# A change to a kernel

A Trainium2 kernel in Tile. Each change is traced through the code before it is run; then its result is given, and at the end why.

## The kernel

This version passes the check below. Parts that the changes do not touch are left out, as marked.

~~~python
from contextlib import ExitStack, contextmanager, nullcontext
from itertools import chain
import concourse.bass as bass
import concourse.tile as tile
from concourse import mybir
from concourse.bass import IndirectOffsetOnAxis, ds
from concourse.masks import make_identity
from concourse._compat import with_exitstack
# ... lines 9 to 14 stand in the diff
PSUM = bass.MemoryType.PSUM
DRAM = bass.MemoryType.DRAM
P = 128
N = 3125
NT = 25
NP = NT * P
LAST = N - (NT - 1) * P
D = 256
E = 50000
EP, EF = 125, 400
GC = 4
NG = (E + NT * (GC * P - 1)) // (GC * P)
NC = NG * GC
NULL_ROW = NP - 1
FG = -(-E // (GC * P))
CH = FG * GC
SG = 7
SC = SG * GC
NS = FG // SG
R = 16
NB = 8
HEADS = 4
HW = 65
NEG = -1.0e30
LN_EPS = 1e-5
AWAY = 1.0e4
NE8 = 8
REG = 3328
GS = 128
MG = 56
FRONT = CH * P - E
SLACK = 700
def rows_of(t):
    return P if t < NT - 1 else LAST
class Net:
    acc_tiles = NT
    def __init__(self, ctx, tc, ins, out, x):
        self.ctx, self.tc, self.nc, self.ins, self.out = ctx, tc, tc.nc, ins, out
        nc = self.nc
        self.keep = ctx.enter_context(tc.tile_pool(name="keep", bufs=1))
        self.scratch(ctx)
        self.banks(ctx)
        self.dram = ctx.enter_context(tc.tile_pool(name="dram", bufs=1, space=DRAM))
# ... lines 58 to 62 left out
        iota_i = keep.tile([P, P], I32, name="iota_i")
        nc.gpsimd.iota(iota_i, pattern=[[1, P]], base=0, channel_multiplier=0)
# ... lines 65 to 67 left out
        nc.gpsimd.iota(iota_c, pattern=[[1, 1]], base=0, channel_multiplier=1)
# ... lines 69 to 77 left out
    def banks(self, ctx):
        self.psum = ctx.enter_context(self.tc.tile_pool(name="psum", bufs=2, space=PSUM))
    def scratch(self, ctx):
        self.wts = ctx.enter_context(self.tc.tile_pool(name="wts", bufs=2))
        self.work = ctx.enter_context(self.tc.tile_pool(name="work", bufs=2))
# ... lines 83 to 101 left out
    def bank(self, tag="mm", bufs=4):
        return self.psum.tile([P, 512], F32, name=tag, tag=tag, bufs=bufs)
    def load_square(self, name, cols=D):
# ... lines 105 to 128 left out
        ps = self.bank("tr", 2)
# ... lines 130 to 134 left out
    def sort_edges(self):
        nc, tc, keep = self.nc, self.tc, self.keep
        self.src_i = keep.tile([P, NC], I32, name="src_i")
# ... lines 138 to 142 left out
        with tc.tile_pool(name="sort", bufs=1) as sp:
# ... lines 144 to 158 left out
            nc.vector.tensor_scalar(ti, raw["dst"], 7, None, op0=ALU.logical_shift_right)
            nc.vector.tensor_copy(bk, ti)
            tl = sp.tile([EP, EF], I32, name="tl")
            nc.vector.tensor_scalar(tl, raw["dst"], P - 1, None, op0=ALU.bitwise_and)
            nc.vector.tensor_copy(rec[:, :, 1], tl)
            nc.vector.tensor_copy(rec[:, :, 0], raw["src"])
            nc.vector.tensor_copy(rec[:, :, 2], wraw)
            etf = sp.tile([EP, EF], F32, name="etf")
            nc.vector.tensor_copy(etf, raw["edge_type_16"])
# ... lines 168 to 188 left out
            gs = sp.tile([P, NT], I32, name="gs")
# ... lines 190 to 196 left out
            base = sp.tile([P, NT], F32, name="base")
# ... lines 198 to 254 left out
    def onehot(self, c, weighted=False):
# ... lines 256 to 265 left out
    def segment_sum(self, table, width, idx, acc, weighted=False):
        nc = self.nc
        nc.gpsimd.memset(acc, 0.0)
        uses = []
        for g in range(NG):
            b = self.bucket(g, uses)
            ga = self.edge.tile([P, GC, width], F32, name="ga", bufs=4)
            ps = self.bank()
            for j in range(GC):
                c = g * GC + j
                self.gather(ga[:, j, :], table, idx, c)
                oh = self.onehot(c, weighted)
                nc.tensor.matmul(ps[:, :width], oh, ga[:, j, :], start=(j == 0), stop=(j == GC - 1))
            a = acc[:, ds(b, 1), :]
            uses.append(nc.vector.tensor_add(a, a, ps[:, None, :width]).ins)
    def sage(self):
        nc, tc, work = self.nc, self.tc, self.work
        W = D + 1
        t1 = self.dram.tile([NP, W], F32, name="sage_t1")
        t2 = self.dram.tile([NP, W], F32, name="sage_t2")
        mv, rs = self.stats(self.x)
        with tc.tile_pool(name="sage", bufs=1) as pool, tc.tile_pool(name="edge0", bufs=2) as self.edge:
            acc = pool.tile([P, self.acc_tiles, W], F32, name="acc")
# ... lines 289 to 329 left out
    def load_columns(self, name, chunks, size=P):
        nc = self.nc
        a = self.ins[name]
        rows = self.work.tile([chunks, size], F32, name="colrows", tag=f"colrows{size}", bufs=2)
        nc.sync.dma_start(out=rows, in_=bass.AP(tensor=a.tensor, offset=a.offset, ap=[[size, chunks], [1, size]]))
        ps = self.bank("tr", 2)
        nc.tensor.transpose(ps[:size, :chunks], rows, self.ident[:chunks, :chunks])
        cols = self.wts.tile([size, chunks], F32, name="cols", tag=f"cols{size}_{chunks}", bufs=2)
# ... lines 338 to 344 left out
        ps = self.bank()
# ... lines 346 to 354 left out
        nc, work = self.nc, self.work
# ... lines 356 to 391 left out
    def normalize(self, gamma=None, beta=None, keep=None):
        nc = self.nc
        src = self.x
        mv, rs = self.stats(src)
        if gamma is not None:
            for t in range(NT):
                self.normal(keep[:, t, :], src[:, t, :], mv, rs, t)
            src = keep
# ... lines 400 to 416 left out
    def moe(self, layer):
# ... lines 418 to 420 left out
        NE, H = 8, 512
        HC = H // P
        with tc.tile_pool(name="moe", bufs=1) as pool, tc.tile_pool(name="moe2", bufs=2) as pool2:
# ... lines 424 to 491 left out
        table = self.dram.tile([NP * R, D], F32, name="rel_table")
        wide = table.rearrange("(n r) d -> n (r d)", r=R)
        with tc.tile_pool(name="rel", bufs=1) as pool, tc.tile_pool(name="rel2", bufs=2) as pool2:
# ... lines 495 to 520 left out
        with tc.tile_pool(name="relacc", bufs=1) as pool, tc.tile_pool(name="edge1", bufs=2) as self.edge:
            acc = pool.tile([P, self.acc_tiles, D], F32, name="acc")
# ... lines 523 to 534 left out
    def switch(self):
        nc, tc, work = self.nc, self.tc, self.work
        pre = "L1_ffn_"
        NE, F = 8, 1024
# ... lines 539 to 543 left out
        with tc.tile_pool(name="sw", bufs=1) as pool:
            zero = pool.tile([P, D], F32, name="zero")
            nc.vector.memset(zero, 0.0)
            top, low = (pool.tile([P, D], F32, name=n) for n in ("top", "low"))
# ... lines 548 to 551 left out
            with tc.tile_pool(name="swx", bufs=1) as xpool:
# ... lines 553 to 613 left out
            with tc.tile_pool(name="sw2", bufs=2) as pool2:
# ... lines 615 to 622 left out
                    rows = pool2.tile([P, CT, D], F32, name="rows")
# ... lines 624 to 693 left out
    def gat_table(self, wx, table, state, pool2):
        nc = self.nc
        W = HEADS * HW
# ... lines 697 to 708 left out
    def gat_edges(self, table, state, acc):
        nc, H = self.nc, HEADS
        W = H * HW
# ... lines 712 to 806 left out
    def gat2(self):
        nc, tc = self.nc, self.tc
        W = HEADS * HW
        table = self.dram.tile([NP, W], F32, name="gat_table2")
        self.normalize()
        with tc.tile_pool(name="gat", bufs=1) as pool, tc.tile_pool(name="gat_2", bufs=2) as pool2:
# ... lines 813 to 822 left out
            acc = pool.tile([P, NT, W], F32, name="acc")
            self.gat_table(wx, table, state, pool2)
            with tc.tile_pool(name="edge2", bufs=2) as self.edge:
# ... lines 826 to 830 left out
    def gat3(self):
        nc, tc = self.nc, self.tc
        W = HEADS * HW
        self.normalize()
        with tc.tile_pool(name="gat", bufs=1) as pool, tc.tile_pool(name="gat_2", bufs=2) as pool2:
# ... lines 836 to 838 left out
            acc = pool.tile([P, NT, W], F32, name="acc")
            for layer in (1, 2):
                pre = "L3_gnn_"
                table = self.dram.tile([NP, W], F32, name=f"gat_table3_{layer}")
# ... lines 843 to 849 left out
                with tc.tile_pool(name="edge3", bufs=2) as self.edge:
# ... lines 851 to 867 left out
        ps = self.bank()
# ... lines 869 to 872 left out
    def shared_experts(self):
        nc, tc, work = self.nc, self.tc, self.work
# ... lines 875 to 886 left out
        with tc.tile_pool(name="se", bufs=1) as pool, tc.tile_pool(name="se2", bufs=2) as pool2:
# ... lines 888 to 906 left out
            for n0 in range(0, NP, 512):
# ... lines 908 to 921 left out
                for t in range(n0 // P, (n0 + n) // P):
# ... lines 923 to 925 left out
                    pt = self.bank("tr", 2)
# ... lines 927 to 947 left out
def spread_node(edges):
    return N * (max(0, edges) / E) ** 2
def closed_before(g):
    return int(max(0.0, spread_node(g * GC * P - FRONT - SLACK) - 0.01)) // P
def open_up_to(g):
    return min(NT, int(spread_node((g + 1) * GC * P - FRONT + SLACK) + 0.01) // P + 1) if g >= 0 else 0
UP = range(FG)
DOWN = range(FG - 1, -1, -1)
CLOSES = {
# ... lines 957 to 962 stand in the diff
LASTS = {ts[0]: ts for ts in [range(1)] + [range(t, t + BLOCK) for t in range(1, NT, BLOCK)]}
class SortedNet(Net):
    acc_tiles = NT + 1
# ... lines 966 to 969 left out
    def bank(self, tag="mm", bufs=None):
        return self.psum.tile([P, 512], F32, name=tag, tag=tag, bufs=self.ring[tag])
# ... lines 972 to 974 left out
    def transposed(self):
        with self.tc.tile_pool(name="feat", bufs=1) as pool:
            self.nT = pool.tile([P, 2, NP], F32, name="nT")
            yield
        self.nT = None
    @contextmanager
    def stage(self, **ring):
        self.ring = ring or {"mm": 4, "tr": 2, "wide": 2}
        with ExitStack() as ctx:
            super().banks(ctx)
            super().scratch(ctx)
            yield
        self.wts = self.work = self.psum = None
    def run(self):
# ... lines 989 to 995 stand in the diff
                    self.moe(0, build)
                with self.transposed(), self.stage():
                    self.relation_table()
            with self.tc.tile_pool(name="sw", bufs=2) as pool:
                load = self.switch_weights(pool)
                with self.transposed(), self.stage(**edges):
                    self.relation_edges()
                with self.stage():
                    self.switch_experts(pool, load)
        with self.stage():
            self.gat2()
        with self.stage():
            self.moe(2)
        with self.stage(mm=3, tr=2, wide=1, aux=2):
            self.gat3()
    def serve(self):
        for _ in range(2 if len(self.queue) < 2 else 4):
            if self.queue and next(self.queue[0], self) is self:
                self.queue.pop(0)
    def follow(self, active, made=()):
        for a in list(active):
            if next(a, active) is active:
                active.remove(a)
# ... lines 1019 to 1037 stand in the diff
    def save(self, i, values):
        self.nc.sync.dma_start(out=self.saved[i][3], in_=values)
    def restore(self, pool):
        for name, shape, dtype, kept in self.saved[1:]:
            tile_ = pool.tile(shape, dtype, name=name)
            self.nc.sync.dma_start(out=tile_, in_=kept)
            setattr(self, name, tile_)
    def to_chunks(self, out, rows):
        nc = self.nc
        ps = self.bank("wide")
        for j in range(GC):
            nc.tensor.transpose(
                ps[:, j * FG : (j + 1) * FG], rows[:, j * P : (j + 1) * P], self.ident[:FG, :FG]
            )
        self.evacuate(
            out.rearrange("p (g j) -> p j g", j=GC), ps[:, :CH].rearrange("p (j g) -> p j g", j=GC)
        )
    def prepare(self, sp):
        nc, tc, keep = self.nc, self.tc, self.keep
        self.src_i = keep.tile([P, CH], I32, name="src_i")
        self.rel_i = self.typed.tile([P, CH], I32, name="rel_i")
        self.dl = keep.tile([P, CH], F32, name="dl")
        self.ew = self.typed.tile([P, CH], F32, name="ew")
        self.gb = keep.tile([1, FG], I32, name="gb")
        self.gl = keep.tile([1, NS], I32, name="gl")
        self.low = keep.tile([P, FG], F32, name="low")
        self.high = keep.tile([P, FG], F32, name="high")
        self.opens = keep.tile([P, NS], F32, name="opens")
        rows = SC * HEADS
        self.saved = []
        self.saves("at_tile", [P, NT + 1, FG], BF16)
        self.flags_d = self.dram.tile([rows, NS, 3, P + 1], BF16, name="flags_d")
        self.saves("gap", [HEADS, CH + 1], F32)
        self.saves("go_on", [HEADS, CH], F32)
        self.saves("go_back", [HEADS, CH], F32)
        self.chunk_of = keep.tile([SC * HEADS, SC], F32, name="chunk_of")
        self.other = keep.tile([SC * HEADS, SC], F32, name="other")
        self.head_of = keep.tile([SC * HEADS, HEADS], F32, name="head_of")
# ... lines 1076 to 1090 stand in the diff
        slot = sp.tile(shape, I32, name="slot")
        nc.vector.tensor_scalar(slot, dst, P - 1, None, op0=ALU.bitwise_and)
        slotf = sp.tile(shape, F32, name="slotf")
# ... lines 1094 to 1099 stand in the diff
        lowi = sp.tile([FG, 6], I32, name="lowi")
        for k, e in enumerate((0, GC * P - 1)):
            edge, bits, tile_ = (lowi[:, 3 * k + i : 3 * k + i + 1] for i in range(3))
            nc.vector.tensor_scalar(edge, dst[:, e : e + 1], 0, None, op0=ALU.max)
            nc.vector.tensor_scalar(bits, edge, P - 1, None, op0=ALU.bitwise_and)
            nc.vector.tensor_scalar(tile_, edge, 7, None, op0=ALU.logical_shift_right)
            nc.vector.tensor_copy(low[:, 2 * k : 2 * k + 2], lowi[:, 3 * k + 1 : 3 * k + 3])
        for k in range(4):
            nc.vector.tensor_scalar(
                first[:FG, k * FG : (k + 1) * FG], self.ident[:FG, :FG], low[:, k : k + 1], None,
                op0=ALU.mult,
            )
        ps = self.bank("wide")
# ... lines 1113 to 1117 left out
        slots = ps[:, :FG]
        nc.vector.tensor_scalar(self.low, slots, self.iota_col, None, op0=ALU.is_le)
        nc.vector.tensor_scalar(self.high, slots, self.iota_col, None, op0=ALU.is_gt)
        ends = ps[:, 2 * FG : 3 * FG].rearrange("p (s k) -> p s k", k=SG)
# ... lines 1122 to 1142 stand in the diff
        yield
        self.to_chunks(self.rel_i, typf)
        yield
        self.to_chunks(self.ew, wgt)
        yield
        at = sp.tile([P, NT + 1, FG], BF16, name="at")
        for t in range(NT + 1):
            nc.vector.tensor_scalar(at[:, t, :], reach, float(t), None, op0=ALU.is_equal)
# ... lines 1151 to 1153 left out
        ci = sp.tile([rows, SC], I32, name="ci")
        nc.gpsimd.iota(ci, pattern=[[-HEADS, SC]], base=0, channel_multiplier=1)
        cf = sp.tile([rows, SC], F32, name="cf")
        nc.vector.tensor_copy(cf, ci)
        inside = sp.tile([rows, SC], F32, name="inside")
        nc.vector.tensor_scalar(inside, cf, 0.0, None, op0=ALU.is_ge)
        nc.vector.scalar_tensor_tensor(
            self.chunk_of, cf, float(HEADS), inside, op0=ALU.is_lt, op1=ALU.mult
        )
        nc.vector.tensor_scalar(self.other, self.chunk_of, -1.0, -10.0 * NEG, op0=ALU.add, op1=ALU.mult)
# ... lines 1164 to 1167 left out
        nc.vector.tensor_scalar(
            self.head_of, self.iota_row[:rows, :HEADS], hd[:, 0:1], None, op0=ALU.is_equal
        )
        pt = self.bank("tr")
# ... lines 1172 to 1179 stand in the diff
            nc.vector.tensor_scalar(
# ... lines 1181 to 1187 stand in the diff
        yield
        within = sp.tile([HEADS, CH], F32, name="within")
        nc.vector.tensor_tensor(within, ends[0], ends[1], op=ALU.not_equal)
        apart = sp.tile([HEADS, CH + 1], F32, name="apart")
        nc.vector.memset(apart, 1.0)
        nc.vector.tensor_tensor(
            apart[:, 1:CH], ends[0][:, 1:], ends[1][:, : CH - 1], op=ALU.not_equal
        )
        nc.vector.tensor_scalar(apart, apart, NEG, None, op0=ALU.mult)
        self.save(gap, apart)
        yield
        for i, o in ((go_on, 0), (go_back, 1)):
            both = sp.tile([HEADS, CH], F32, name="both", bufs=2)
            nc.vector.scalar_tensor_tensor(
                both, within, NEG, apart[:, o : CH + o], op0=ALU.mult, op1=ALU.add
            )
            self.save(i, both)
        yield
        by_row = sp.tile([rows, NS, P], F32, name="by_row")
        for s in range(NS):
            nc.sync.dma_start(
                out=by_row[:, s, :],
                in_=dst_d[s][:, None, :].to_broadcast([SC, HEADS, P]),
            )
        yield
        flags = sp.tile([rows, NS, P], BF16, name="flags")
        mask = sp.tile([rows, NS, P + 1], BF16, name="mask", bufs=2)
        nc.vector.memset(mask, NEG)
        nc.vector.tensor_tensor(
            flags[:, :, 1:], by_row[:, :, 1:], by_row[:, :, : P - 1], op=ALU.not_equal
        )
        yield
        nc.vector.tensor_scalar(mask[:, :, 1:P], flags[:, :, 1:], NEG, None, op0=ALU.mult)
        nc.sync.dma_start(out=self.flags_d[:, :, 0, :], in_=mask)
        yield
        for i, e in ((1, 0), (2, P - 1)):
            nc.vector.tensor_tensor(
                flags, by_row, by_row[:, :, e : e + 1].to_broadcast([rows, NS, P]), op=ALU.not_equal
            )
            yield
            mask = sp.tile([rows, NS, P + 1], BF16, name="mask", bufs=2)
            nc.vector.memset(mask[:, :, P:], NEG)
            nc.vector.tensor_scalar(mask[:, :, :P], flags, NEG, None, op0=ALU.mult)
            nc.sync.dma_start(out=self.flags_d[:, :, i, :], in_=mask)
            yield
    def bucket(self, g, uses, tiles=None):
        tiles = self.gb if tiles is None else tiles
        with self.tc.issue_after(uses[-2]) if len(uses) > 1 else nullcontext():
            return self.nc.vector.value_load(tiles[0:1, g : g + 1], min_val=0, max_val=NT - 1)
    def onehots(self, g):
        oh = self.edge.tile([P, GC, P], F32, name="oh", bufs=3)
        self.nc.vector.tensor_tensor(
            oh, self.iota_row[:, None, :].to_broadcast([P, GC, P]),
            self.dl[:, g * GC : (g + 1) * GC, None].to_broadcast([P, GC, P]), op=ALU.is_equal,
        )
        return oh
    def add_group(self, acc, b, g, ps, width):
        nc = self.nc
        for mask, t in ((self.low, b), (self.high, b + 1)):
            a = acc[:, ds(t, 1), :].rearrange("p o d -> p (o d)")
            last = nc.vector.scalar_tensor_tensor(
# ... lines 1249 to 1259 stand in the diff
            ps = self.bank()
            if not weighted:
                ohs = self.onehots(g)
            for c in chunks:
                j = c - g * GC
                self.gather(ga[:, j, :], table, idx, c)
                oh = self.onehot(c, True) if weighted else ohs[:, j, :]
                nc.tensor.matmul(
                    ps[:, :width], oh, ga[:, j, :], start=(c == chunks[0]), stop=(c == chunks[-1])
# ... lines 1269 to 1284 stand in the diff
        Q = 5
        t1 = self.dram.tile([NP, W], F32, name="sage_t1")
        t2 = self.dram.tile([NP, W], F32, name="sage_t2")
        with tc.tile_pool(name="sage", bufs=1) as pool, tc.tile_pool(name="edge0", bufs=2) as self.edge:
            acc = pool.tile([P, NT + 1, W], F32, name="acc")
            masks = self.prepare(sp)
            next(masks)
            for q in range(0, NT, Q):
                rows = work.tile([P, Q, W], F32, name="rows_q", bufs=2)
                nc.vector.memset(rows[:, :, D], 1.0)
                self.normal_tiles(work, rows[:, :, :D], self.x, range(q, q + Q))
                self.stored = nc.sync.dma_start(
                    out=t1[q * P : (q + Q) * P, :].rearrange("(t p) d -> p t d", p=P), in_=rows
                ).ins
# ... lines 1299 to 1306 stand in the diff
                    b = self.load_row(f"L0_gnn_b{layer + 1}")
                def close(t):
                    deg = work.tile([P, 1], F32, name="deg", bufs=3)
                    nc.vector.tensor_scalar(deg, acc[:, t, D:], 1.0, None, op0=ALU.max)
                    nc.vector.reciprocal(deg, deg)
                    mean = work.tile([P, D], F32, name="mean", bufs=3)
                    nc.vector.tensor_scalar(mean, acc[:, t, :D], deg, None, op0=ALU.mult)
                    yield
                    pt = self.bank("aux")
                    for k in range(2):
                        nc.tensor.transpose(
                            pt[:, k * P : (k + 1) * P], mean[:, k * P : (k + 1) * P], self.ident
                        )
                    mT = work.tile([P, 2, P], F32, name="mT", bufs=3)
                    nc.scalar.activation(mT, pt[:, : 2 * P].rearrange("p (k n) -> p k n", k=2), AF.Copy)
                    yield
                    ps = self.bank("aux")
                    for k in range(2):
                        nc.tensor.matmul(ps[:, :D], mT[:, k, :], wl[:, k, :], start=(k == 0), stop=False)
                    for k in range(2):
                        nc.tensor.matmul(
                            ps[:, :D], self.nT[:, k, t * P : (t + 1) * P], wr[:, k, :], start=False, stop=False
                        )
                    nc.tensor.matmul(ps[:, :D], self.ones[0:1, :], b, start=False, stop=True)
                    if layer == 1:
                        n = rows_of(t)
                        nc.vector.tensor_add(self.x[:n, t, :], self.x[:n, t, :], ps[:n, :D])
                        return
                    row = work.tile([P, W], F32, name="row", bufs=4)
                    nc.scalar.activation(row[:, :D], ps[:, :D], AF.Relu)
                    nc.scalar.activation(row[:, D:], self.ones[:, 0:1], AF.Copy)
                    nc.sync.dma_start(out=t2[t * P : (t + 1) * P, :], in_=row)
                    yield
                    ps = self.bank("aux")
                    for k in range(2):
                        nc.tensor.transpose(ps[:, k * P : (k + 1) * P], row[:, k * P : (k + 1) * P], self.ident)
# ... lines 1343 to 1349 stand in the diff
        for k in range(2):
            nc.tensor.transpose(ps[:, k * P : (k + 1) * P], src[:, k * P : (k + 1) * P], self.ident)
        nc.scalar.activation(
            self.nT[:, :, t * P : (t + 1) * P], ps[:, : 2 * P].rearrange("p (k n) -> p k n", k=2), AF.Copy
        )
    def clear_slots(self, pool):
# ... lines 1356 to 1365 stand in the diff
            yield
    def normal_tiles(self, pool, out, src, ts):
        nc, n = self.nc, len(ts)
        st = pool.tile([P, n, 6], F32, name="st", tag=f"st{n}", bufs=2)
        mv = pool.tile([P, n, 2], F32, name="mv", tag=f"mv{n}", bufs=2)
        rs = pool.tile([P, n], F32, name="rs", tag=f"rs{n}", bufs=2)
        for i, t in enumerate(ts):
            nc.vector.bn_stats(out=st[:, i, :], in_=src[:, t, :])
# ... lines 1374 to 1376 left out
        for i, t in enumerate(ts):
            nc.vector.tensor_scalar(
                out[:, i, :], src[:, t, :], mv[:, i, 0:1], rs[:, i : i + 1], op0=ALU.subtract, op1=ALU.mult
            )
    def argmax(self, pool, g, rank, n, ne, tag):
# ... lines 1382 to 1385 left out
        nc.vector.tensor_tensor(oh, g, m[:, :, None].to_broadcast([P, n, ne]), op=ALU.is_equal)
        ranks = rank[:, None, :].to_broadcast([P, n, ne])
# ... lines 1388 to 1390 left out
        nc.vector.tensor_tensor(oh, ranks, top[:, :, None].to_broadcast([P, n, ne]), op=ALU.is_equal)
        return m, oh
    def moe(self, layer, build=None):
        nc, tc = self.nc, self.tc
        pre = f"L{layer}_ffn_"
        first = layer == 0
        NE, H = NE8, 512
        HC = H // P
        Q = 5
        W = 2 * H
        with tc.tile_pool(name="moe", bufs=1) as pool, tc.tile_pool(name="moe2", bufs=2) as pool2:
# ... lines 1402 to 1505 left out
            def pick(engine, k, g, most):
# ... lines 1507 to 1509 left out
            def load(g):
# ... lines 1511 to 1543 left out
            def fall(g):
# ... lines 1545 to 1548 left out
                for f in range(HC):
                    last = nc.tensor.matmul(
# ... lines 1551 to 1605 left out
        nc.vector.tensor_scalar(begin, begin, float(GS), None, op0=ALU.mult)
        nc.vector.scalar_tensor_tensor(begin, e, float(REG), begin, op0=ALU.mult, op1=ALU.add)
# ... lines 1608 to 1628 left out
    def relation_weights(self):
        with self.tc.tile_pool(name="rel", bufs=1) as pool:
# ... lines 1631 to 1633 left out
    def mix_relations(self, pool):
# ... lines 1635 to 1637 left out
        for b in range(NB):
            base = pool.tile([P, 2, D], F32, name="basis", bufs=2)
# ... lines 1640 to 1650 left out
    def relation_table(self):
# ... lines 1652 to 1654 left out
        wide = self.rel_table.rearrange("(n r) d -> n (r d)", r=R)
        self.sw_buf = self.dram.tile([NE8 * SLOTS + NP, D], F32, name="switch_buf")
        self.sw_y = self.dram.tile([NE8 * CAP, D], F32, name="switch_y")
        with tc.tile_pool(name="rel2", bufs=2) as pool:
            zero = pool.tile([P, SLOTS * D // P], F32, name="zero", bufs=1)
            nc.vector.memset(zero, 0.0)
            for t in range(NT):
# ... lines 1662 to 1679 left out
                nc.sync.dma_start(out=wide[t * P : (t + 1) * P, :], in_=rel)
            nc.sync.dma_start(out=self.nT_d, in_=self.nT)
    def relation_edges(self):
# ... lines 1683 to 1687 left out
        with tc.tile_pool(name="relacc", bufs=1) as pool, tc.tile_pool(name="edge1", bufs=2) as self.edge:
            acc = pool.tile([P, self.acc_tiles, D], F32, name="acc")
            def close(t):
                ps = self.bank("wide")
                for k in range(2):
                    nc.tensor.matmul(
                        ps[:, :D], self.nT[:, k, t * P : (t + 1) * P], loop[:, k, :], start=(k == 0), stop=False
                    )
                nc.tensor.matmul(ps[:, :D], self.ones[0:1, :], bias, start=False, stop=True)
                yield
                nc.vector.tensor_add(acc[:, t, :], acc[:, t, :], ps[:, :D])
                r = rows_of(t)
# ... lines 1700 to 1705 stand in the diff
        nc, tc = self.nc, self.tc
        pre = "L1_ffn_"
        NE = NE8
        wg = pool.tile([P, 2, NE], F32, name="wg")
# ... lines 1710 to 1712 left out
        nc.vector.tensor_scalar(rank, self.iota_row[:, :NE], -1.0, float(NE), op0=ALU.mult, op1=ALU.add)
# ... lines 1714 to 1716 left out
        nc.vector.tensor_scalar(
            tok, self.iota_row[:, :NT], float(P), float(NE * SLOTS), op0=ALU.mult, op1=ALU.add
        )
        nc.vector.tensor_scalar(tok, tok, self.iota_col, None, op0=ALU.add)
        base = pool.tile([P, NE], F32, name="base")
        nc.vector.tensor_scalar(base, self.iota_row[:, :NE], float(SLOTS), None, op0=ALU.mult)
        self.sw_prb = self.keep.tile([P, NT], F32, name="sw_prb")
        self.sw_from = self.keep.tile([P, NT], I32, name="sw_from")
# ... lines 1725 to 1791 left out
    def switch_weights(self, pool):
# ... lines 1793 to 1795 left out
        def load(e):
# ... lines 1797 to 1807 left out
    def switch_experts(self, wpool, load):
        nc, tc = self.nc, self.tc
        pre = "L1_ffn_"
        NE, F, S = NE8, 1024, SLOTS
        FC, CT = F // P, S // P
        with tc.tile_pool(name="sw2", bufs=2) as pool2:
# ... lines 1814 to 1817 left out
                rows = pool2.tile([P, CT, D], F32, name="rows")
# ... lines 1819 to 1892 left out
    def table_row(self, wx, table, er, pool, t, src, tags=("tr", "mm")):
        nc = self.nc
        ps = self.bank(tags[0])
# ... lines 1896 to 1900 left out
        ps = self.bank(tags[1])
# ... lines 1902 to 1925 left out
        ps = self.bank("tr")
# ... lines 1927 to 1934 left out
        ps = self.bank("tr")
# ... lines 1936 to 1959 left out
    def gat_weigh(self, s, tiles, carry, erw, er, out):
        nc, edge = self.nc, self.edge
        n = SC * HEADS
        flags = edge.tile([n, 3, P + 1], BF16, name="flags", bufs=2)
# ... lines 1964 to 2024 left out
        ps = self.bank("tr")
# ... lines 2026 to 2034 left out
        left = edge.tile([P, HEADS], F32, name="left", bufs=2)
        nc.vector.tensor_sub(left, fade[:, 0, :], fade[:, 1, :])
        nc.vector.tensor_scalar(left, left, 0.0, None, op0=ALU.min)
        nc.scalar.activation(left, left, AF.Exp)
        nc.vector.tensor_scalar(left, left, -1.0, self.opens[:, s : s + 1], op0=ALU.add, op1=ALU.mult)
        nc.vector.tensor_scalar(left, left, 1.0, None, op0=ALU.add)
# ... lines 2041 to 2071 left out
    def gat_windows(self, er, pool):
        nc = self.nc
        _, shape, dtype, kept = self.saved[0]
# ... lines 2075 to 2084 left out
        parts = pool.tile([P, FG, HEADS, 3], BF16, name="parts", bufs=1)
# ... lines 2086 to 2092 left out
    def gat_edges(self, table, erw, acc, pool, close):
# ... lines 2094 to 2098 left out
        carry, uses, weighed, reached, active, tiles = [first], [], [], [], [], {}
# ... lines 2100 to 2112 left out
        for _ in adding:
# ... lines 2114 to 2130 left out
        low = self.work.tile([P, D], F32, name="low_part", bufs=3)
# ... lines 2132 to 2137 left out
        nc.vector.scalar_tensor_tensor(h, h, 0.0, low, op0=ALU.max, op1=ALU.add)
# ... lines 2139 to 2148 left out
        table = self.dram.tile([NP, D + HEADS], F32, name="gat_table2")
        with tc.tile_pool(name="gat", bufs=1) as pool:
            self.restore(pool)
            acc = pool.tile([P, NT + 1, D + HEADS], F32, name="acc")
# ... lines 2153 to 2167 left out
                def close(t):
                    r = rows_of(t)
                    h = self.gat_tile(acc, t, r)
                    low = self.elu_low(h, r)
                    yield
                    self.elu_add(h, low, t, r)
# ... lines 2174 to 2179 left out
        with tc.tile_pool(name="gat", bufs=1) as pool:
            self.restore(pool)
            acc = pool.tile([P, NT + 1, D + HEADS], F32, name="acc")
# ... lines 2183 to 2213 left out
                def close(t):
                    r = rows_of(t)
                    hid = self.work.tile([P, D], F32, name="hid_row", bufs=3)
                    nc.sync.dma_start(out=hid, in_=hid_d[t * P : (t + 1) * P, :])
                    nc.vector.tensor_add(hid[:r, :], hid[:r, :], bias[1][:r, :])
                    yield
                    h = self.gat_tile(acc, t, r)
                    nc.vector.tensor_add(h, h, hid[:r, :])
                    low = self.elu_low(h, r)
                    yield
                    self.elu_add(h, low, t, r)
                    if t in LASTS:
                        self.queue.append(self.expert_block(experts, LASTS[t]))
# ... lines 2227 to 2232 left out
        def load(name, shape, source, rows=None, **sizes):
# ... lines 2234 to 2258 left out
        w["pick"] = pool.tile([NE, NE, E2], F32, name="se_pick")
        nc.vector.tensor_copy(w["pick"], self.ident[:NE, :NE, None].to_broadcast([NE, NE, E2]))
# ... lines 2261 to 2265 left out
        wide = [P, n, ne]
# ... lines 2267 to 2291 left out
        rows = pool.tile([P, 2, most], F32, name="se_h1", bufs=1).rearrange("p k (n o) -> p (k n o)", o=1)
        rows = rows[:, : n * D].rearrange("p (n d) -> p n d", d=D)
# ... lines 2294 to 2389 left out
def edges_unsorted(tc, ins):
    nc = tc.nc
    F = GC * P
    with tc.tile_pool(name="fit", bufs=1) as pool, tc.tile_pool(name="fit_ps", bufs=1, space=PSUM) as psum:
        dst = ins["dst"]
        raw = pool.tile([FG, F], I32, name="raw")
        head = pool.tile([1, F], I32, name="head")
# ... lines 2397 to 2400 left out
        nc.gpsimd.iota(before_i, pattern=[[1, FG]], base=-1, channel_multiplier=-1)
        before = pool.tile([FG, FG], F32, name="before")
        nc.vector.tensor_copy(before, before_i)
        nc.vector.tensor_scalar(before, before, 0.0, None, op0=ALU.is_equal)
# ... lines 2405 to 2409 left out
        ps = psum.tile([P, 512], F32, name="last")
# ... lines 2411 to 2428 left out
        sums = pool.tile([FG, 2], F32, name="sums")
# ... lines 2430 to 2435 left out
        ps = psum.tile([P, 512], F32, name="count")
# ... lines 2437 to 2443 left out
    head = ctx.enter_context(tc.tile_pool(name="head", bufs=1))
# ... lines 2445 to 2469 left out
~~~

## The check

Each version is built for the chip and then run in the instruction-level simulator with its race detector on. The run must end, and the outputs must be finite and agree with the reference within bounds. A version can fail by a data race, a semaphore race, a deadlock, NaN or inf, wrong values, a read of memory that it has not written, or a refusal by the build. The simulator fills memory that was never written with NaN and refuses most reads of bytes that still belong to an earlier tile. Tile gives a tile its slot at its first write; tiles of one tag take their slots in the order in which the code first writes them, while other ready work may be reordered; a deadlock over slots is found when the kernel is built. The race detector takes semaphore waits and drains, with what follows from them, as order. Queue order serves between TensorE's matmuls and transposes, except in the row-tile case below; on another engine it does not order a compute instruction's write after an earlier compute instruction's read, whatever the distance. It also counts as data races, when nothing orders them, two engines on one PSUM bank and 32-partition quadrant, reads included; two matmuls from different row tiles of one tiling mode into one bank and quadrant; and two Pool instructions in which different Q7 cores both read or both write the same 16 partitions, the cores being counted from each operand's start partition. A wait on an engine's compute instruction covers its earlier compute instructions. Most reads of SBUF or PSUM bytes last written under another tensor's name are refused, padding included.

## Change 1, to the kernel above

~~~diff
--- before.py
+++ after.py
@@ -9,6 +9,7 @@
 F32 = mybir.dt.float32
 I32 = mybir.dt.int32
 BF16 = mybir.dt.bfloat16
+F16 = mybir.dt.float16
 AF = mybir.ActivationFunctionType
 ALU = mybir.AluOpType
 AX = mybir.AxisListType
@@ -957,6 +958,17 @@
     UP: [range(closed_before(g), closed_before(g + 1) if g + 1 < FG else NT) for g in UP],
     DOWN: [range(open_up_to(g) - 1, open_up_to(g - 1) - 1, -1) for g in UP],
 }
+HUB = 2
+SUB = 16
+HG = next(g for g in UP if open_up_to(g) > HUB)
+HUBS = [
+    [
+        g for g in range(HG)
+        if int(max(0.0, spread_node(g * GC * P - FRONT - SLACK) - 0.01)) // SUB <= q
+        and int(spread_node((g + 1) * GC * P - FRONT + SLACK) + 0.01) // SUB >= q
+    ]
+    for q in range(HUB * P // SUB)
+]
 BLOCK = 2
 SLOTS = 512
 CAP = -(-5 * N // (4 * NE8))
@@ -989,7 +1001,7 @@
         edges = {"mm": 4, "tr": 1, "wide": 1, "aux": 2}
         with self.tc.tile_pool(name="relidx", bufs=1) as self.typed:
             with self.tc.tile_pool(name="prep", bufs=1) as sp:
-                with self.transposed(), self.stage(**edges):
+                with self.transposed(), self.stage(mm=3, tr=1, wide=1, aux=1, hub=2):
                     self.sage(sp)
             with self.relation_weights() as build:
                 with self.stage():
@@ -1019,19 +1031,20 @@
         for a in made:
             if next(a, active) is not active:
                 active.append(a)
-    def load_rows(self, pool, name, dtype, fill):
+    def load_rows(self, pool, name, dtype, fill, engine):
         nc = self.nc
         rows = pool.tile([FG, GC * P], dtype, name="rows_" + name)
         head = pool.tile([1, GC * P], dtype, name="head", tag="head", bufs=2)
         a = self.ins[name]
         a = a if len(a.shape) == 1 else a.rearrange("e o -> (e o)")
-        nc.gpsimd.memset(rows[0:1, :FRONT], fill)
+        engine.memset(rows[0:1, :FRONT], fill)
         nc.sync.dma_start(
             out=rows[1:, :], in_=a[GC * P - FRONT :].rearrange("(g f) -> g f", f=GC * P)
         )
         nc.sync.dma_start(out=head, in_=a[: GC * P].rearrange("(o f) -> o f", o=1))
-        nc.gpsimd.tensor_copy(rows[0:1, FRONT:], head[:, : GC * P - FRONT])
-        return rows
+        yield rows
+        engine.tensor_copy(rows[0:1, FRONT:], head[:, : GC * P - FRONT])
+        yield rows
     def saves(self, name, shape, dtype):
         self.saved.append((name, shape, dtype, self.dram.tile(shape, dtype, name=name + "_d")))
         return len(self.saved) - 1
@@ -1076,15 +1089,13 @@
         self.rows_of_head = keep.tile([HEADS, SC * HEADS], F32, name="rows_of_head")
         self.dl_d = self.dram.tile([FG, GC * P], BF16, name="dl_d")
         dst_d = self.dram.tile([NS, SC, P], F32, name="dst_d")
-        src = self.load_rows(sp, "src", I32, 0)
-        dst = self.load_rows(sp, "dst", I32, -1)
+        src, dst = list(
+            zip(self.load_rows(sp, "src", I32, 0, nc.gpsimd), self.load_rows(sp, "dst", I32, -1, nc.gpsimd))
+        )[-1]
         srcf = sp.tile([FG, GC * P], F32, name="srcf")
         nc.gpsimd.tensor_copy(srcf, src)
         self.to_chunks(self.src_i, srcf)
         yield
-        with self.tc.issue_after(self.stored):
-            wgt = self.load_rows(sp, "edge_weight1", F32, 0.0)
-            typ = self.load_rows(sp, "edge_type_16", I32, 0)
         shape = [FG, GC * P]
         dstf = sp.tile(shape, F32, name="dstf")
         nc.vector.tensor_copy(dstf, dst)
@@ -1094,6 +1105,8 @@
         nc.vector.tensor_copy(slotf, slot)
         nc.vector.memset(slotf[0:1, :FRONT], -AWAY)
         self.to_chunks(self.dl, slotf)
+        self.dstc = sp.tile([P, CH], F32, name="dstc")
+        self.to_chunks(self.dstc, dstf)
         first = sp.tile([P, 4 * FG], F32, name="first", tag="square")
         nc.vector.memset(first, 0.0)
         low = sp.tile([FG, 4], F32, name="lowbits")
@@ -1122,21 +1135,28 @@
         nc.vector.tensor_scalar(self.opens, ends[:, :, SG - 1], self.iota_col, None, op0=ALU.is_equal)
         reach = sp.tile([P, FG], F32, name="reach")
         nc.vector.tensor_add(reach, self.high, ps[:, FG : 2 * FG])
-        yield
-        yield from self.gat_masks(sp, dstf, slotf, srcf, wgt, typ, reach, dst_d)
-    def gat_masks(self, sp, dstf, slotf, srcf, wgt, typ, reach, dst_d):
-        nc = self.nc
+        self.by_edge = dstf, slotf, srcf, reach, dst_d
+        yield
+    def gat_masks(self, sp):
+        nc = self.nc
+        dstf, slotf, srcf, reach, dst_d = self.by_edge
         at_tile, gap, go_on, go_back = range(4)
         rows = SC * HEADS
         shape = [FG, GC * P]
-        with self.tc.issue_after(self.stored):
-            nc.sync.dma_start(
-                out=dst_d.rearrange("s c p -> (s c p)").rearrange("(g f) -> g f", g=FG), in_=dstf
-            )
+        loads = [
+            self.load_rows(sp, name, dtype, 0, nc.vector) for name, dtype in (("edge_weight1", F32), ("edge_type_16", I32))
+        ]
+        for load in loads:
+            next(load)
+        nc.sync.dma_start(
+            out=dst_d.rearrange("s c p -> (s c p)").rearrange("(g f) -> g f", g=FG), in_=dstf
+        )
         slotb = sp.tile(shape, BF16, name="slotb")
         nc.vector.tensor_copy(slotb, slotf)
         nc.sync.dma_start(out=self.dl_d[:, :], in_=slotb)
-        yield
+        for _ in range(4):
+            yield
+        wgt, typ = (next(load) for load in loads)
         typf = sp.tile(shape, F32, name="typf")
         nc.vector.tensor_copy(typf, typ)
         nc.vector.scalar_tensor_tensor(typf, srcf, float(R), typf, op0=ALU.mult, op1=ALU.add)
@@ -1172,8 +1192,6 @@
         nc.tensor.transpose(pt[:HEADS, :rows], self.head_of, self.ident[:rows, :rows])
         nc.vector.tensor_copy(self.rows_of_head, pt[:HEADS, :rows])
         yield
-        dstc = sp.tile([P, CH], F32, name="dstc", tag="square")
-        self.to_chunks(dstc, dstf)
         ends = []
         for k, e in enumerate((0, P - 1)):
             pick = sp.tile([P, HEADS], F32, name="pick", bufs=2)
@@ -1181,7 +1199,7 @@
                 pick, self.iota_col.to_broadcast([P, HEADS]), float(e), None, op0=ALU.is_equal
             )
             ps = self.bank("wide")
-            nc.tensor.matmul(ps[:HEADS, :CH], pick, dstc, start=True, stop=True)
+            nc.tensor.matmul(ps[:HEADS, :CH], pick, self.dstc, start=True, stop=True)
             end = sp.tile([HEADS, CH], F32, name=f"end{k}")
             nc.vector.tensor_copy(end, ps[:HEADS, :CH])
             ends.append(end)
@@ -1249,11 +1267,13 @@
                 a, ps[:, :width], mask[:, g : g + 1], a, op0=ALU.mult, op1=ALU.add
             )
         return last.ins
-    def segment_sum(self, table, width, idx, acc, close, weighted=False, aside=None, order=DOWN):
-        nc = self.nc
-        (nc.vector if aside is None else nc.gpsimd).memset(acc, 0.0)
+    def segment_sum(self, table, width, idx, acc, close, weighted=False, aside=None, order=DOWN, skip=0):
+        nc = self.nc
         uses, active, self.queue = [], [], []
+        last = [t for g in range(skip, -1, -1) for t in CLOSES[order][g]] if skip else ()
         for g in order:
+            if g < skip:
+                continue
             b = self.bucket(g, uses)
             chunks = range(max(g * GC, FRONT // P), (g + 1) * GC)
             ga = self.edge.tile([P, GC, width], F32, name="ga", bufs=5)
@@ -1269,16 +1289,18 @@
                 )
             self.added = self.add_group(acc, b, g, ps, width)
             uses.append(self.added)
-            self.follow(active, [close(t) for t in CLOSES[order][g]])
+            self.follow(active, [close(t) for t in CLOSES[order][g]] if g > skip or not skip else ())
             self.serve()
             if aside is not None:
                 next(aside, None)
+                next(aside, None)
+        if skip:
+            for _ in aside:
+                pass
+        self.follow(active, [close(t) for t in last])
         while active or self.queue:
             self.follow(active)
             self.serve()
-        if aside is not None:
-            for _ in aside:
-                pass
     def sage(self, sp):
         nc, tc, work = self.nc, self.tc, self.work
         W = D + 1
@@ -1299,8 +1321,18 @@
                 for i in range(Q):
                     self.turn(rows[:, i, :], q + i)
             next(masks)
-            masks = chain(masks, self.clear_slots(pool))
+            counts, late = ExitStack(), ExitStack()
+            counting = counts.enter_context(tc.tile_pool(name="counting", bufs=1))
+            hub = counting.tile([P, NT, HUB * P], F32, name="hub")
+            def second():
+                yield from self.hub_sum(t2, W, hub, acc)
+                counts.close()
+                masking = late.enter_context(tc.tile_pool(name="masking", bufs=1))
+                yield from self.gat_masks(masking)
+                yield from self.clear_slots(masking)
+            aside = chain(self.count_hub(counting, hub), self.hub_sum(t1, W, hub, acc)), second()
             for layer in range(2):
+                (nc.vector if layer else nc.gpsimd).memset(acc, 0.0)
                 with tc.issue_after(self.stored):
                     wl = self.load_square(f"L0_gnn_W{layer + 1}_l")
                     wr = self.load_square(f"L0_gnn_W{layer + 1}_r")
@@ -1343,7 +1375,74 @@
                     nc.scalar.activation(
                         self.nT[:, :, t * P : (t + 1) * P], ps[:, : 2 * P].rearrange("p (k n) -> p k n", k=2), AF.Copy
                     )
-                self.segment_sum((t1, t2)[layer], W, self.src_i, acc, close, aside=None if layer else masks)
+                self.segment_sum((t1, t2)[layer], W, self.src_i, acc, close, aside=aside[layer], skip=HG)
+            late.close()
+    def count_hub(self, pool, hub):
+        nc, n = self.nc, HG * GC
+        cols = NT * SUB
+        iota = []
+        for name, width, base in (("lo", P, 0), ("key", cols, 1)):
+            i = pool.tile([P, width], I32, name=f"iota_{name}_i", tag="iota_i")
+            nc.gpsimd.iota(i, pattern=[[1, width]], base=base, channel_multiplier=0)
+            f = pool.tile([P, width], F16, name=f"iota_{name}")
+            nc.vector.tensor_copy(f, i)
+            iota.append(f)
+        dst = pool.tile([P, n], I32, name="hub_dst")
+        nc.vector.tensor_copy(dst, self.dstc[:, :n])
+        parts = []
+        for name, of, op, by in (
+            ("hi", self.src_i[:, :n], ALU.logical_shift_right, 7),
+            ("lo", self.src_i[:, :n], ALU.bitwise_and, P - 1),
+            ("sub", dst, ALU.logical_shift_right, SUB.bit_length() - 1),
+            ("low", dst, ALU.bitwise_and, SUB - 1),
+        ):
+            i = pool.tile([P, n], I32, name=f"hub_{name}_i", tag="hub_i")
+            nc.vector.tensor_scalar(i, of, by, None, op0=op)
+            f = pool.tile([P, n], F32, name=f"hub_{name}")
+            nc.vector.tensor_copy(f, i)
+            parts.append(f)
+        hi, lo, sub, low = parts
+        nc.vector.tensor_scalar(hi, hi, float(SUB), 1.0, op0=ALU.mult, op1=ALU.add)
+        nc.vector.tensor_add(low, low, hi)
+        yield
+        for q, gs in enumerate(HUBS):
+            if not gs:
+                nc.gpsimd.memset(hub[:, :, q * SUB : (q + 1) * SUB], 0.0)
+                continue
+            c, m = gs[0] * GC, len(gs) * GC
+            key = pool.tile([P, n], F32, name="hub_key", bufs=2)
+            nc.vector.scalar_tensor_tensor(
+                key[:, :m], sub[:, c : c + m], float(q), low[:, c : c + m], op0=ALU.is_equal, op1=ALU.mult
+            )
+            ps = self.bank("hub")
+            for g in gs:
+                for k in range(g * GC, (g + 1) * GC):
+                    a = pool.tile([P, P], F16, name="hub_a", bufs=4)
+                    b = pool.tile([P, cols], F16, name="hub_b", bufs=4)
+                    nc.vector.tensor_scalar(a, iota[0], lo[:, k : k + 1], None, op0=ALU.is_equal)
+                    nc.vector.tensor_scalar(b, iota[1], key[:, k - c : k - c + 1], None, op0=ALU.is_equal)
+                    nc.tensor.matmul(ps[:, :cols], a, b, start=(k == c), stop=(k == c + m - 1))
+                yield
+            nc.scalar.activation(
+                hub[:, :, q * SUB : (q + 1) * SUB], ps[:, :cols].rearrange("p (h w) -> p h w", w=SUB), AF.Copy
+            )
+    def hub_sum(self, table, width, hub, acc):
+        nc, Q = self.nc, 5
+        sums = [self.bank("hub") for _ in range(HUB)]
+        for q in range(0, NT, Q):
+            rows = self.work.tile([P, Q, width], F32, name="rows_q", bufs=2)
+            nc.sync.dma_start(out=rows, in_=table[q * P : (q + Q) * P, :].rearrange("(t p) d -> p t d", p=P))
+            for i in range(Q):
+                for t, ps in enumerate(sums):
+                    nc.tensor.matmul(
+                        ps[:, :width], hub[:, q + i, t * P : (t + 1) * P], rows[:, i, :],
+                        start=(q + i == 0), stop=(q + i == NT - 1),
+                    )
+                if i % 2:
+                    yield
+        for t, ps in enumerate(sums):
+            nc.vector.tensor_add(acc[:, t, :], acc[:, t, :], ps[:, :width])
+        yield
     def turn(self, src, t):
         nc = self.nc
         ps = self.bank("tr")
@@ -1356,10 +1455,13 @@
         nc = self.nc
         self.slots_d = self.dram.tile([NE8 * REG, D], F32, name="slots_d")
         self.y_d = self.dram.tile([MG * GS, D], F32, name="slot_y_d")
+        zeros = [pool.tile([P, GC * D], F32, name=f"zero{i}") for i in range(2)]
+        for zero in zeros:
+            nc.vector.memset(zero, 0.0)
         for r in range(0, NE8 * REG, GC * P):
-            zero = pool.tile([P, GC * D], F32, name="zero", bufs=1)
+            zero = zeros[r // (GC * P) % 2]
             with self.tc.issue_after(self.added):
-                nc.vector.memset(zero, 0.0)
+                nc.vector.memset(zero[:, 0:1], 0.0)
             nc.sync.dma_start(
                 out=self.slots_d[r : r + GC * P, :].rearrange("(p c) d -> p (c d)", p=P), in_=zero
             )
@@ -1700,6 +1802,7 @@
                 xt = self.x[:r, t, :]
                 nc.vector.scalar_tensor_tensor(xt, acc[:r, t, :], 0.0, xt, op0=ALU.max, op1=ALU.add)
                 self.queue.append(route(t))
+            nc.vector.memset(acc, 0.0)
             route = self.switch_route(pool)
             self.segment_sum(self.rel_table, D, self.rel_i, acc, close, weighted=True, order=UP)
     def switch_route(self, pool):
~~~

### Trace

1. Hunks in order.
 - `F16` is added.
 - Constants `HUB=2`, `SUB=16`, `HG`, `HUBS` are added.
 - The sage stage's PSUM ring becomes mm 3, tr 1, wide 1, aux 1, hub 2.
 - `load_rows` becomes a generator that takes an engine.
 - `prepare` loads only src and dst, keeps `self.dstc`, and ends after its second yield.
 - `gat_masks` takes its own pool and loads weights and types.
 - `segment_sum` gains `skip`, defers some closes, and loses its memset.
 - `sage` gains pools `counting` and `masking`, and runs `count_hub`, `hub_sum`, `gat_masks` and `clear_slots` aside.
 - `clear_slots` has two zero tiles.
 - `relation_edges` does its own memset.

2. PSUM. 3+1+1+1+2 = 8 banks, and the Trainium skill's PSUM page gives 8. Can aux=1 deadlock when several `close` generators are active? Each segment allocates `aux`, writes it and evacuates it before its `yield`, so no generator holds the bank across one. `count_hub` holds one hub bank per q and evacuates it with `nc.scalar.activation`. `hub_sum` holds two and starts only after `count_hub` ends, by `chain`. Closed.

3. `HG`. `open_up_to(g) > 2` needs a spread node of at least 256, so e ≥ 14311, so (g+1)·512+524 ≥ 14311, giving g = 26. n = 104 chunks. For g=25 the upper edge is 13836, node 239, subtile 14. So q=15 has an empty list and takes `nc.gpsimd.memset(hub[...], 0.0)`: every hub column is written. The bounds are monotone in g, so each list is contiguous and the flags `k == c` and `k == c + m - 1` bracket the group.

4. Counting. The key is (src>>7)·16 + (dst&15) + 1, at most 24·16+15+1 = 400, against an iota of 1..400; fp16 holds these exactly. Does padding count? Its dst is -1, whose shift by 4 equals no q, so the key is 0 and matches no column. The result at `[src lo, hi*16+low]` is viewed as `p h w` and lands at `hub[:, hi, q*16+low]`. In `hub_sum`, `hub[:, q+i, t*128:...]` as stationary contracts over the source partition and yields destination rows. The indices agree.

5. Padding rows. The matmul now reads all 3200 table rows, so a NaN times zero would spread. In t1, `normal_tiles` reads all 128 partitions of every x tile, so these bytes were already read by the original; column D is memset to 1. In t2, `row` is written on all partitions from `acc` zeroed by memset and from `nT`. Whether x's padding is finite rests on left-out lines, but no printed line makes it NaN.

6. Skipped groups and closes. `CLOSES[DOWN][26]` closes tile 2, and lower groups close tiles 1 and 0. `last` gathers these and follows them after `for _ in aside`, so tiles 0 and 1 close after `hub_sum` adds into them. In layer 1 the aside also runs to its end. For relation edges skip=0, `last=()`, so the added `follow` only advances active closes. Closed.

7. Generators. `next(masks)` twice reaches `self.by_edge`. `zip` advances both loaders through both yields; two heads fit `bufs=2`. In `gat_masks` both loaders run to `yield rows`, then the copies. `self.dstc` and `self.src_i` are written before `count_hub` reads them. The `iota_i` tag mixes 128 and 400 columns, and each tile is read only over what it wrote. Closed.

8. Pool nesting. `counting` opens above `sage` and `edge0`; `counts.close()` runs with nothing opened above it, then `masking` opens there, and `late.close()` precedes the outer exits. The order is a stack.

9. Zero tiles. `memset(zero[:, 0:1])` touches bytes a previous DMA read; Tile orders that write. The `issue_after(self.added)` names a VectorE instruction already issued. Closed.

10. Space, since `masking` sits above everything live. Does moving the tiles grow the peak? `prep` stays open. Against the original, `head` now exists in both pools (+4096), `dstc` no longer shares tag "square" with `first` (+1568), and the second zero adds 4096: +9760 bytes.

11. The total in bytes per partition, from the printed tiles (x taken as fp32).
 - x 25600, nT 25600, acc 26·257·4 = 26728: 77928.
 - ga 5·4112 = 20560, oh 6144: 104632.
 - work: rows_q 10280, mean 3072, mT 3072, row 4112: 125168.
 - wts: wl and wr 4096, one b row 1024 (sizes inferred from their use): 130288.
 - prep: two rows 4096, heads 4096, srcf/dstf/slot/slotf 8192, dstc 1568, first 1568, reach 392: 150200.
 - masking: two rows 4096, heads 4096, slotb 1024, typf 2048, at 5096, ci/cf/inside 336, ends 3136, within 1568, apart 1572, both 3136, by_row 7168, flags 3584, masks 7224, zeros 8192: 202476.
 - keep: src_i and dl 3136, gb/gl/low/high/opens/chunk_of/other/head_of/rows_of_head about 1976, ident/iota_row/iota_i/ones about 2048: 209636.
 - typed: rel_i and ew 3136: 212772.
 - small tiles (st, mv, rs, deg, pick, lowi) about 450: about 213200.

12. The Trainium skill's SBUF page gives 224 KiB less a 16 KiB descriptor scratch, about 208 KiB, that is 212992 bytes. The sum is slightly above that before the second buffer of the bias row, padding and the left-out constants. The original, by the same sum, is about 203500 and fits. The counting phase does not bind: hub 25600 plus about 10200 is under the masking pool's 52000. The excess is small and several sizes are inferred, so this is probable rather than certain.

13. Operand legality. `tensor_scalar` on fp16 with fp32 `[P,1]` scalars, an fp16 matmul into fp32 PSUM, and logical ops on int32 are all of accepted kinds. GpSimd touches only SBUF. PSUM is evacuated by ScalarE and VectorE.

14. Weighing. Arithmetic, closes, banks and ordering all close on printed lines. The only place left open is the SBUF peak during layer 1, when `masking` with its duplicated heads and two zero tiles stands on `prep`, `nT`, `acc` and the edge pool. That would show when the kernel is built, ahead of any run. The forecast is a refusal for lack of space, with a pass as the close alternative should the unseen sizes be smaller.

Verdict before the run: the build refuses it (chance of passing: 45 in 100).

### Result

The version was refused by the build.

~~~text
ValueError: Not enough space for pool "masking" with 51.25 kb per partition, max_allocated=0 in MemoryType.SB. There was 42.625 kb per partition left
  Pool allocated at kernel.py:1330
  line 2570, in kernel: kernel_body(tc, ins, out)
~~~

## Trying a fix

Steps 10 to 12 place the fault: `masking` asks for 51.25 kb with 42.625 left, 8.625 too many. `zero0` and `zero1` can reuse the two `mask` slots, and `by_row` the slot of `at`; each earlier use precedes them in program order.

~~~diff
--- before.py
+++ after.py
@@ -1166,5 +1166,5 @@
         self.to_chunks(self.ew, wgt)
         yield
-        at = sp.tile([P, NT + 1, FG], BF16, name="at")
+        at = sp.tile([P, NT + 1, FG], BF16, name="at", tag="by_row")
         for t in range(NT + 1):
             nc.vector.tensor_scalar(at[:, t, :], reach, float(t), None, op0=ALU.is_equal)
@@ -1222,5 +1222,5 @@
             self.save(i, both)
         yield
-        by_row = sp.tile([rows, NS, P], F32, name="by_row")
+        by_row = sp.tile([rows, NS, P], F32, name="by_row", tag="by_row")
         for s in range(NS):
             nc.sync.dma_start(
@@ -1230,5 +1230,5 @@
         yield
         flags = sp.tile([rows, NS, P], BF16, name="flags")
-        mask = sp.tile([rows, NS, P + 1], BF16, name="mask", bufs=2)
+        mask = sp.tile([rows, NS, P + 1], BF16, name="mask", tag="mask", bufs=2)
         nc.vector.memset(mask, NEG)
         nc.vector.tensor_tensor(
@@ -1244,5 +1244,5 @@
             )
             yield
-            mask = sp.tile([rows, NS, P + 1], BF16, name="mask", bufs=2)
+            mask = sp.tile([rows, NS, P + 1], BF16, name="mask", tag="mask", bufs=2)
             nc.vector.memset(mask[:, :, P:], NEG)
             nc.vector.tensor_scalar(mask[:, :, :P], flags, NEG, None, op0=ALU.mult)
@@ -1456,5 +1456,5 @@
         self.slots_d = self.dram.tile([NE8 * REG, D], F32, name="slots_d")
         self.y_d = self.dram.tile([MG * GS, D], F32, name="slot_y_d")
-        zeros = [pool.tile([P, GC * D], F32, name=f"zero{i}") for i in range(2)]
+        zeros = [pool.tile([P, GC * D], F32, name=f"zero{i}", tag="mask", bufs=2) for i in range(2)]
         for zero in zeros:
             nc.vector.memset(zero, 0.0)
~~~

Two 4096-byte slots now serve three masks and both zeros, saving about 7.06 kb; sharing `at` saves 4.98 kb. The pool falls to about 39.2 kb against 42.625. Both zeros fit two slots, and their full memsets follow the last mask stores, so no slot cycle arises. The left-out lines after `at` likely only save it; a later use would deadlock. A second fault in code not yet run remains possible. Chance of passing: 77 in 100.

The patched version passed the check.

The pass confirms that the pool fits and that the shared slots form no cycle; the patched version was not run on a chip. The patch cures the fault for the check. It gives up some overlap: `by_row` waits for `at`, and the zeros wait for earlier `mask` stores. That `at` has no later use rested on left-out lines, as the forecast said; a later use would be sure to deadlock only if it had to come after the first write of `by_row`, since other ready work may be reordered. Halving the windows of `by_row`, `flags` and `mask` would be another place; no sharing was tested alone.

## Why change 1 failed

The rule comes from the message: a pool must fit in what the pools still open leave. Before the change these lines drew on `prep` and the `sage` pool, with one `head` pair, one zero tile, and `dstc` sharing tag "square" with `first`, so no second pool stood on top. Distinct names give distinct slots even when the uses never overlap; one tag lets uses that follow each other share a slot.

On a chip. The build refuses this version, so no program exists and nothing reaches a chip.

The trace in hindsight. The forecast of a refusal was right. Steps 10 and 11 decided it, and their added bytes and pool total hold. Step 12 is false in "The excess is small": the shortage was 8832 bytes, where the trace's own total exceeded 212992 by only about 208. The sum of what lies below `masking` was therefore too low; it rested on inferred weight sizes and left-out lines, as steps 11 and 12 say. For the same reason "about 203500" for the passing kernel is too low; 9760 less 8832 suggests about 928 bytes spare. The refusal settled the doubt about the SBUF peak, and the pass of the patched version bears out the outcome of steps 2 to 9 for this check.

To carry over. When a change moves scratch tiles into a later pool that opens above pools still alive, add up that pool's tiles, with each tag's `bufs` and any tags no longer shared, against the space left at that moment.
